# Masked attention, then routed expert feed-forward with a residual add

A Trainium2 kernel in raw Bass, and a series of changes to it. Each change is traced through the code, then its result is given.

For each of 16 batches the kernel projects queries, splits them into three bfloat16 parts, and copies these by DMA into a ring of five `stack` buffers whose rows pair a left and a right operand. The tensor engine multiplies each stack twice, once to find the row maxima and once, with the mask and maximum rows added, to feed the exponentials. Attention results are projected, given router logits and a gate, and written to `rows_dram`. Tokens are then ranked by expert into 23 tiles, gathered through the `got` ring, passed through one expert per tile, added to x and scattered to the output.

## The inputs

The reference program's inputs, by name, type and shape:

~~~text
x: float32 [16, 128, 256]
cond_2048: float32 [16, 256]
L0_cond_Wq: float32 [128, 128]
L0_cond_Wo: float32 [128, 128]
L0_ffn_router_w: float32 [8, 256]
L0_ffn_gate_w: float32 [8, 176, 256]
L0_ffn_up_w: float32 [8, 176, 256]
L0_ffn_down_w: float32 [8, 256, 176]
~~~

## The kernel

This version passes the check below.

~~~python
from contextlib import ExitStack
import numpy as np
import concourse.bass as bass
from concourse import mybir
F32 = mybir.dt.float32
BF16 = mybir.dt.bfloat16
I32 = mybir.dt.int32
U32 = mybir.dt.uint32
ALU = mybir.AluOpType
ACT = mybir.ActivationFunctionType
AX = mybir.AxisListType
P = 128
NEG = -1e30
NH = 8
DK = P // NH
SRING = 6
LEFT = (0, 1, 2, 0, 0, 1)
RIGHT = (0, 1, 0, 1, 2, 0)
ROWS = 6 * DK
ROW_MASK = ROWS
ROW_MAX = ROW_MASK + 1
ROWS2 = ROW_MAX + 2
NSTACK = 5
NPARTS = 4
NV = 3
NX = 6
NCOND = 4
def adaln_ffn(nc, x, cond, wqT, wvT, woT, routerT, guT, dnT, out):
    B, D, T = x.shape
    E = routerT.shape[1]
    I2 = guT.shape[2]
    I = I2 // 2
    IR = I - P
    NT = T // P
    VC = 2 * DK
    HG = P // VC
    NG = NH // HG
    TOK = B * D
    NS = TOK // P + E - 1
    HL = T + E
    LG = P
    GATE = HL
    XROW = HL + 1
    ROW = XROW + T
    CX = P + E
    HOT = 11
    assert D == P and NT == 2 and B == 16
    ctx = ExitStack()
    with ctx:
        def sb(name, shape, dt=F32):
            return ctx.enter_context(nc.sbuf_tensor(name, shape, dt))
        def sem(name):
            return ctx.enter_context(nc.semaphore(name))
        def sems(name, n):
            return [sem(f"{name}{i}") for i in range(n)]
        bank = [ctx.enter_context(nc.psum_tensor(f"bank{i}", [P, 512], F32)) for i in range(8)]
        Q, VM, POST, PV = 5, 6, 7, 4
        rows_dram = nc.dram_tensor("rows_dram", [TOK, ROW], F32, kind="Internal").ap()
        ident = sb("ident", [P, P])
        ident_b = sb("ident_b", [P, P], BF16)
        turn_rt = sb("turn_rt", [P, NT, CX])
        before = sb("before", [P, P], BF16)
        ones_b = sb("ones_b", [P, P], BF16)
        iota_col = sb("iota_col", [P, P], BF16)
        iota_e = sb("iota_e", [P, E], U32)
        iota_p = sb("iota_p", [P, B, NS], BF16)
        iota_b = sb("iota_b", [P, B, NS], BF16)
        iota_s = sb("iota_s", [P, B, NS], BF16)
        fill = sb("fill", [P, E, B])
        tile_e = sb("tile_e", [1, NS, E])
        wq_sb = sb("wq_sb", [P, P])
        wv_sb = sb("wv_sb", [P, P])
        wo_sb = sb("wo_sb", [P, P])
        gu_sb = sb("gu_sb", [P, NT, E, I2])
        dn_sb = sb("dn_sb", [P, E, T])
        dn2_sb = sb("dn2_sb", [IR, E, T])
        cond_sb = sb("cond_sb", [B, T])
        mask2 = sb("mask2", [B, 2, NH, T], BF16)
        cond_all = sb("cond_all", [P, NCOND, T])
        x_sb = sb("x_sb", [P, NX, T])
        q_sb = sb("q_sb", [P, 2, T])
        qm = sb("qm", [P, 2, T])
        rest = sb("rest", [P, 2, T])
        parts = sb("parts", [P, NPARTS, 3, T], BF16)
        stack = [sb(f"stack{r}", [P, 2, NH, T], BF16) for r in range(NSTACK)]
        v_sb = sb("v_sb", [P, NV, NT, NH, VC])
        row_max = sb("row_max", [P, 2, NT, NH])
        max_parts = sb("max_parts", [P, 2, NT, 2, NH], BF16)
        max_rows = sb("max_rows", [2 * NH, 2, T], BF16)
        probs = sb("probs", [P, NH, NT, T])
        pv_sb = sb("pv_sb", [P, NG, T])
        rsum = sb("rsum", [P, NT * NH])
        ctx_sb = sb("ctx_sb", [P, NT, P])
        cx_sb = sb("cx_sb", [P, HL])
        h_sb = sb("h_sb", [P, 3, XROW])
        top = sb("top", [P, 2, E])
        best = sb("best", [P, 2, E], U32)
        gap = sb("gap", [P, B])
        gap_e = sb("gap_e", [P, B])
        gap_1 = sb("gap_1", [P, B])
        onehot = sb("onehot", [P, B, E], BF16)
        earlier = sb("earlier", [P, B + 1, E], BF16)
        filled = sb("filled", [P, E, B])
        tiles = sb("tiles", [P, E])
        tiles_to = sb("tiles_to", [P, E])
        one_e = sb("one_e", [P, E])
        start = sb("start", [P, E])
        start_of = sb("start_of", [P, B, E])
        first_tile = sb("first_tile", [P, B])
        rank_of = sb("rank_of", [P, B, E])
        rank = sb("rank", [P, B])
        rank_i = sb("rank_i", [P, B], I32)
        hi_i = sb("hi_i", [P, B], I32)
        lo_i = sb("lo_i", [P, B], I32)
        rank_hi = sb("rank_hi", [P, B])
        hi = sb("hi", [P, B])
        lo = sb("lo", [P, B])
        lo_hot = sb("lo_hot", [P, B, P], BF16)
        hi_hot = sb("hi_hot", [P, B, NS], BF16)
        cols = sb("cols", [P, B, 2, NS], BF16)
        table = sb("table", [P, NS])
        token = sb("token", [P, NS])
        empty = sb("empty", [P, NS])
        take_i = sb("take_i", [P, NS], I32)
        put_i = sb("put_i", [P, NS], I32)
        expert_cmp = sb("expert_cmp", [1, NS, E])
        expert_f = sb("expert_f", [1, NS])
        expert_i = sb("expert_i", [1, NS], I32)
        got = [sb(f"got{r}", [P, ROW]) for r in range(SRING)]
        gotT = sb("gotT", [P, 2, NT, P])
        silu = sb("silu", [P, 2, I])
        act_sb = sb("act_sb", [P, 2, I])
        actT = sb("actT", [P, 2, NT, P])
        y_sb = [sb(f"y_sb{r}", [P, T]) for r in range(SRING)]
        consts_made = sem("consts_made")
        iotas_made = sem("iotas_made")
        rows_made = sem("rows_made")
        values_made = sem("values_made")
        turn_made = sem("turn_made")
        cond_in = sem("cond_in")
        cond_all_in = sems("cond_all_in", NCOND)
        x_in = sems("x_in", NX)
        wq_in = sem("wq_in")
        wv_in = sem("wv_in")
        wo_in = sem("wo_in")
        router_in = sem("router_in")
        experts_in = sem("experts_in")
        mask_made = sem("mask_made")
        x_out = sem("x_out")
        q_done = sem("q_done")
        q_copied = sem("q_copied")
        qm_made = sem("qm_made")
        part0_made = sem("part0_made")
        rest_made = sem("rest_made")
        parts_made = sem("parts_made")
        first_masked = sem("first_masked")
        first_hi = sem("first_hi")
        first_rest = sem("first_rest")
        first_parts = sem("first_parts")
        stack_in = sems("stack_in", NSTACK)
        mask_in = sems("mask_in", NSTACK)
        v_done = sem("v_done")
        v_copied = sem("v_copied")
        s1_done = sem("s1_done")
        max_done = sem("max_done")
        max_hi_made = sem("max_hi_made")
        max_lo_made = sem("max_lo_made")
        max_turned = sem("max_turned")
        max_copied = sem("max_copied")
        max_in = sems("max_in", 2)
        s2_done = sem("s2_done")
        exp_done = sem("exp_done")
        pv_done = sem("pv_done")
        pv_copied = sem("pv_copied")
        pvT_done = sem("pvT_done")
        recip_done = sem("recip_done")
        norm_done = sem("norm_done")
        cx_done = sem("cx_done")
        cx_copied = sem("cx_copied")
        h_done = sem("h_done")
        h_copied = sem("h_copied")
        h_out = sems("h_out", 3)
        top_made = sem("top_made")
        gap_made = sem("gap_made")
        best_made = sem("best_made")
        onehot_made = sem("onehot_made")
        gap_exp = sem("gap_exp")
        gap_added = sem("gap_added")
        gate_made = sem("gate_made")
        added = sem("added")
        route_step = sem("route_step")
        ranks_done = sem("ranks_done")
        cols_made = sem("cols_made")
        lo_made = sem("lo_made")
        lo_hot_made = sem("lo_hot_made")
        rest_hot_made = sem("rest_hot_made")
        table_done = sem("table_done")
        take_made = sem("take_made")
        put_made = sem("put_made")
        experts_found = sem("experts_found")
        got_in = sems("got_in", SRING)
        g_turned = sem("g_turned")
        g_copied = sem("g_copied")
        gu_done = sem("gu_done")
        silu_done = sem("silu_done")
        act_done = sem("act_done")
        a_turned = sem("a_turned")
        a_copied = sem("a_copied")
        dn_done = sem("dn_done")
        y_done = sem("y_done")
        y_out = sems("y_out", SRING)
        N_EXPERT_DMAS = 14
        STEPS = B + 4
        def there(b):
            return 0 <= b < B
        block = ctx.enter_context(nc.Block())
        @block.gpsimd
        def _(pool):
            g = nc.gpsimd
            g.memset(ident[:, :], 0.0).then_inc(consts_made, 1)
            pool.wait_ge(consts_made, 1)
            g.affine_select(out=ident[:, :], in_=ident[:, :], compare_op=ALU.not_equal, fill=1.0, base=0,
                            pattern=[[-1, P]], channel_multiplier=1).then_inc(consts_made, 1)
            g.memset(v_sb[:, :, :, :, :], 0.0).then_inc(values_made, 1)
            pool.wait_ge(values_made, 1)
            g.memset(v_sb[:, :, :, :, DK:DK + 1], 1.0).then_inc(values_made, 1)
            pool.wait_ge(consts_made, 2)
            g.tensor_copy(ident_b[:, :], ident[:, :]).then_inc(consts_made, 1)
            g.tensor_copy(turn_rt[:, 0, 0:P], ident[:, :]).then_inc(turn_made, 1)
            g.tensor_copy(turn_rt[:, 1, E:CX], ident[:, :]).then_inc(turn_made, 1)
            def make_parts(b):
                k, r = b % 2, b % NPARTS
                pool.wait_ge(q_copied, b)
                pool.wait_ge(cond_all_in[b % NCOND], 16 * (b // NCOND + 1))
                if b == 2:
                    pool.wait_ge(first_parts, 2)
                g.tensor_tensor(qm[:, k, :], q_sb[:, k, :], cond_all[:, b % NCOND, :], ALU.mult).then_inc(qm_made, 1)
                pool.wait_ge(qm_made, b)
                if b >= NPARTS:
                    old = b - NPARTS
                    pool.wait_ge(stack_in[old % NSTACK], 16 * 12 * (old // NSTACK + 1))
                g.tensor_copy(parts[:, r, 0, :], qm[:, k, :]).then_inc(part0_made, 1)
                pool.wait_ge(part0_made, b)
                g.tensor_tensor(rest[:, k, :], qm[:, k, :], parts[:, r, 0, :], ALU.subtract).then_inc(rest_made, 1)
                g.tensor_tensor(parts[:, r, 1, :], qm[:, k, :], parts[:, r, 0, :], ALU.subtract).then_inc(parts_made, 1)
                pool.wait_ge(rest_made, b)
                pool.wait_ge(parts_made, 2 * b - 1)
                g.tensor_tensor(parts[:, r, 2, :], rest[:, k, :], parts[:, r, 1, :], ALU.subtract).then_inc(parts_made, 1)
            def split_max(b):
                k = b % 2
                pool.wait_ge(max_done, NH * (b + 1))
                if b >= 2:
                    pool.wait_ge(max_turned, b - 1)
                g.tensor_copy(max_parts[:, k, :, 0, :], row_max[:, k, :, :]).then_inc(max_hi_made, 1)
                pool.wait_ge(max_hi_made, b + 1)
                g.tensor_tensor(max_parts[:, k, :, 1, :], row_max[:, k, :, :], max_parts[:, k, :, 0, :],
                                ALU.subtract).then_inc(max_lo_made, 1)
            def add_tokens(b):
                pool.wait_ge(onehot_made, b + 1)
                if b > 0:
                    pool.wait_ge(added, b)
                g.tensor_tensor(earlier[:, b + 1, :], earlier[:, b, :], onehot[:, b, :], ALU.add).then_inc(added, 1)
            def add_gap(b):
                pool.wait_ge(gap_exp, b + 1)
                g.tensor_scalar(gap_1[:, b:b + 1], gap_e[:, b:b + 1], 1.0, None, ALU.add).then_inc(gap_added, 1)
            def iota(ap, pattern, base=0, per_partition=0):
                g.iota(ap, pattern, base=base, channel_multiplier=per_partition,
                       allow_small_or_imprecise_dtypes=True).then_inc(iotas_made, 1)
            make_parts(1)
            make_parts(2)
            g.memset(one_e[:, :], 1.0).then_inc(iotas_made, 1)
            g.memset(earlier[:, 0, :], 0.0).then_inc(iotas_made, 1)
            iota(iota_e[:, :], [[1, E]])
            for s in range(STEPS):
                if there(s - 1):
                    split_max(s - 1)
                if there(s + 3):
                    make_parts(s + 3)
                if there(s - 4):
                    add_tokens(s - 4)
                    add_gap(s - 4)
                if s == 1:
                    g.memset(before[:, :], 1.0).then_inc(consts_made, 1)
                    g.memset(ones_b[:, :], 1.0).then_inc(consts_made, 1)
                    pool.wait_ge(consts_made, 5)
                    g.affine_select(out=before[:, :], in_=before[:, :], compare_op=ALU.is_gt, fill=0.0, base=0,
                                    pattern=[[1, P]], channel_multiplier=-1).then_inc(consts_made, 1)
                    iota(iota_col[:, :], [[1, P]])
                if s == 2:
                    iota(iota_p[:, :, :], [[0, B], [0, NS]], 0, 1)
                if s == 3:
                    iota(iota_b[:, :, :], [[1, B], [0, NS]], 1)
                if s == 4:
                    iota(iota_s[:, :, :], [[0, B], [1, NS]])
                if s == 5:
                    iota(fill[:, :, :], [[0, E], [P, B]])
                    iota(tile_e[:, :, :], [[1, NS], [0, E]])
                    pool.wait_ge(iotas_made, 9)
            pool.wait_ge(lo_made, 1)
            for b in range(HOT, B):
                g.tensor_scalar(lo_hot[:, b, :], iota_col[:, :], lo[:, b:b + 1], None, ALU.is_equal).then_inc(rest_hot_made, 1)
            for k in range(3):
                pool.wait_ge(h_out[k], 16 * len(range(k, B, 3)))
            pool.wait_ge(x_out, 16 * B)
            pool.wait_ge(take_made, 1)
            out_rows = out.rearrange("b d t -> (b d) t")
            for n in range(NS + SRING):
                c, m = n % SRING, n - SRING
                if m >= 0:
                    pool.wait_ge(y_done, m + 1)
                    if m == 0:
                        pool.wait_ge(put_made, 1)
                    g.indirect_dma_start(out_rows, bass.IndirectOffsetOnAxis(ap=put_i[:, m:m + 1], axis=0),
                                         y_sb[c][:, :], None, bounds_check=TOK - 1,
                                         oob_is_err=False).then_inc(y_out[c], 16)
                if n < NS:
                    g.indirect_dma_start(got[c][:, :], None, rows_dram[:, :],
                                         bass.IndirectOffsetOnAxis(ap=take_i[:, n:n + 1], axis=0)).then_inc(got_in[c], 16)
            for c in range(SRING):
                pool.wait_ge(y_out[c], 16 * len(range(c, NS, SRING)))
        def load_x(eng, b):
            if b >= NX:
                eng.wait_ge(v_done, b - NX + 1)
            eng.dma_start(x_sb[:, b % NX, :], x[b]).then_inc(x_in[b % NX], 16)
        def load_cond(eng, b):
            if b == NCOND:
                eng.wait_ge(first_masked, 1)
            elif b > NCOND:
                eng.wait_ge(qm_made, b - NCOND)
            eng.dma_start(cond_all[:, b % NCOND, :], cond[b:b + 1, :].to_broadcast([P, T])).then_inc(cond_all_in[b % NCOND], 16)
        def stack_part(eng, b, side, slot):
            part = (LEFT, RIGHT)[side][slot]
            eng.dma_start(stack[b % NSTACK][slot * DK:(slot + 1) * DK, side, :, :],
                          parts[:, b % NPARTS, part, :]).then_inc(stack_in[b % NSTACK], 16)
        def need_parts(eng, b):
            if b == 0:
                eng.wait_ge(first_parts, 2)
            else:
                eng.wait_ge(parts_made, 2 * b)
            if b >= NSTACK:
                eng.wait_ge(s2_done, NH * (b - NSTACK + 1))
        def stack_first(eng, side):
            eng.wait_ge(first_hi, 1)
            for slot in range(6):
                if (LEFT, RIGHT)[side][slot] == 0:
                    stack_part(eng, 0, side, slot)
            for part in (1, 2):
                eng.wait_ge(first_parts, part)
                for slot in range(6):
                    if (LEFT, RIGHT)[side][slot] == part:
                        stack_part(eng, 0, side, slot)
        @block.sync
        def _(sp):
            def read_mask(b):
                k = b % NSTACK
                if b == 0:
                    sp.wait_ge(mask_made, 2)
                if b < NSTACK:
                    sp.wait_ge(rows_made, b + 1)
                sp.dma_start(stack[k][ROW_MASK:ROW_MASK + 1, :, :, :], mask2[b:b + 1, :, :, :]).then_inc(mask_in[k], 16)
            def stack_parts(b):
                need_parts(sp, b)
                for slot in range(6):
                    stack_part(sp, b, 0, slot)
                for slot in range(2):
                    stack_part(sp, b, 1, slot)
            def write_row(b):
                sp.wait_ge(gate_made, b + 1)
                sp.dma_start(rows_dram[b * P:(b + 1) * P, 0:XROW], h_sb[:, b % 3, :]).then_inc(h_out[b % 3], 16)
            def write_x(b):
                sp.dma_start(rows_dram[b * P:(b + 1) * P, XROW:ROW], x[b]).then_inc(x_out, 16)
            def load_experts(i):
                if i < 8:
                    k, e = i // 4, i % 4 * 2
                    sp.dma_start(gu_sb[:, k, e:e + 2, :],
                                 guT[e:e + 2, k * P:(k + 1) * P, :].rearrange("e p i -> p e i")).then_inc(experts_in, 16)
                elif i < 12:
                    e = (i - 8) * 2
                    sp.dma_start(dn_sb[:, e:e + 2, :], dnT[e:e + 2, 0:P, :].rearrange("e i t -> i e t")).then_inc(experts_in, 16)
                else:
                    e = (i - 12) * 4
                    sp.dma_start(dn2_sb[:, e:e + 4, :], dnT[e:e + 4, P:I, :].rearrange("e i t -> i e t")).then_inc(experts_in, 16)
            for b in range(4):
                load_x(sp, b)
            stack_first(sp, 0)
            stack_parts(1)
            read_mask(0)
            read_mask(1)
            sp.dma_start(wo_sb[:, :], woT).then_inc(wo_in, 16)
            sp.dma_start(turn_rt[:, 0, P:CX], routerT[0:P, :]).then_inc(router_in, 16)
            sp.dma_start(turn_rt[:, 1, 0:E], routerT[P:2 * P, :]).then_inc(router_in, 16)
            for s in range(STEPS):
                if there(s + 2):
                    stack_parts(s + 2)
                    read_mask(s + 2)
                if there(s + 4):
                    load_x(sp, s + 4)
                    load_cond(sp, s + 4)
                if there(s - 5):
                    write_row(s - 5)
                if there(s - 2):
                    write_x(s - 2)
                if 0 <= s - 2 < N_EXPERT_DMAS:
                    load_experts(s - 2)
            write_row(B - 1)
        @block.tensor
        def _(pe):
            t_ = nc.tensor
            def project_q(b):
                pe.wait_ge(x_in[b % NX], 16 * (b // NX + 1))
                if b == 0:
                    pe.wait_ge(wq_in, 16)
                elif b == 1:
                    pe.wait_ge(first_masked, 1)
                else:
                    pe.wait_ge(q_copied, b - 1)
                t_.matmul(bank[Q][:, 0:T], wq_sb[:, :], x_sb[:, b % NX, :], start=True, stop=True).then_inc(q_done, 1)
            def project_v(b):
                if b == 0:
                    pe.wait_ge(wv_in, 16)
                else:
                    pe.wait_ge(max_copied, b)
                for k in range(NT):
                    mm = t_.matmul(bank[VM][:, T + k * P:T + (k + 1) * P], x_sb[:, b % NX, k * P:(k + 1) * P], wv_sb[:, :],
                                   start=True, stop=True)
                mm.then_inc(v_done, 1)
            def turn_max(b):
                pe.wait_ge(max_lo_made, b + 1)
                pe.wait_ge(v_copied, b + 1)
                if b == 0:
                    pe.wait_ge(consts_made, 3)
                to = bank[VM][:, :].bitcast(BF16)
                for q in range(NT):
                    mm = t_.transpose(to[0:2 * NH, q * P:(q + 1) * P],
                                      max_parts[:, b % 2, q, :, :].rearrange("p a h -> p (a h)"), ident_b[:, :])
                mm.then_inc(max_turned, 1)
            def scores_for_max(b, h):
                k, n = b % NSTACK, NH * b + h
                if h == 0:
                    pe.wait_ge(stack_in[k], 16 * 12 * (b // NSTACK + 1))
                if n >= 2:
                    pe.wait_ge(max_done, n - 1)
                for q in range(NT):
                    mm = t_.matmul(bank[h % 2][:, q * T:(q + 1) * T], stack[k][0:ROWS, 0, h, q * P:(q + 1) * P],
                                   stack[k][0:ROWS, 1, h, :], start=True, stop=True)
                mm.then_inc(s1_done, 1)
            def scores_for_exp(b, h):
                k, n = b % NSTACK, NH * b + h
                if h == 0:
                    pe.wait_ge(max_in[b % 2], 16 * (b // 2 + 1))
                    pe.wait_ge(mask_in[k], 16 * (b // NSTACK + 1))
                if n >= 2:
                    pe.wait_ge(exp_done, n - 1)
                for q in range(NT):
                    mm = t_.matmul(bank[2 + h % 2][:, q * T:(q + 1) * T], stack[k][0:ROWS2, 0, h, q * P:(q + 1) * P],
                                   stack[k][0:ROWS2, 1, h, :], start=True, stop=True)
                mm.then_inc(s2_done, 1)
            def apply_probs(b, g, k):
                if k == 0:
                    pe.wait_ge(exp_done, NH * b + HG * (g + 1))
                    if g == 0:
                        pe.wait_ge(v_copied, b + 1)
                        if b > 0:
                            pe.wait_ge(pv_copied, b)
                for c in range(HG):
                    mm = t_.matmul(bank[PV][c * VC:(c + 1) * VC, g * T:(g + 1) * T], v_sb[:, b % NV, k, HG * g + c, :],
                                   probs[:, HG * g + c, k, :], start=(k == 0), stop=(k == NT - 1))
                if k == NT - 1:
                    mm.then_inc(pv_done, 1)
            def turn_products(b):
                pe.wait_ge(pv_copied, b + 1)
                if b > 0:
                    pe.wait_ge(h_copied, b)
                for q in range(NT):
                    for g in range(NG):
                        mm = t_.transpose(bank[POST][:, (q * NG + g) * P:(q * NG + g + 1) * P],
                                          pv_sb[:, g, q * P:(q + 1) * P], ident[:, :])
                mm.then_inc(pvT_done, 1)
            def turn_context(b):
                pe.wait_ge(norm_done, b + 1)
                if b == 0:
                    pe.wait_ge(router_in, 32)
                    pe.wait_ge(turn_made, 2)
                for k in range(NT):
                    mm = t_.matmul(bank[POST][:, k * P:k * P + CX], ctx_sb[:, k, :], turn_rt[:, k, :],
                                   start=(k == 0), stop=(k == NT - 1), skip_group_check=True)
                mm.then_inc(cx_done, 1)
            def project_out(b):
                pe.wait_ge(cx_copied, b + 1)
                if b == 0:
                    pe.wait_ge(wo_in, 16)
                t_.matmul(bank[POST][:, 0:HL], wo_sb[:, :], cx_sb[:, :], start=True, stop=True).then_inc(h_done, 1)
            project_q(0)
            project_q(1)
            project_q(2)
            for s in range(STEPS):
                for h in range(NH):
                    if there(s):
                        scores_for_max(s, h)
                    if there(s - 2):
                        scores_for_exp(s - 2, h)
                    if h in (0, 1) and there(s - 3):
                        apply_probs(s - 3, 1, h)
                    if h == 2:
                        if there(s - 1):
                            turn_max(s - 1)
                        if there(s + 3):
                            project_q(s + 3)
                    if h == 3 and there(s - 3):
                        turn_products(s - 3)
                    if h == 4 and there(s):
                        project_v(s)
                    if h in (5, 6) and there(s - 2):
                        apply_probs(s - 2, 0, h - 5)
                    if h == 5 and there(s - 3):
                        turn_context(s - 3)
                    if h == 7 and there(s - 3):
                        project_out(s - 3)
            pe.wait_ge(added, B)
            pe.wait_ge(consts_made, 6)
            t_.matmul(bank[0][:, 0:B * E], before[:, :], onehot[:, :, :].rearrange("p b e -> p (b e)"), start=True, stop=False)
            t_.matmul(bank[0][:, 0:B * E], ones_b[:, :], earlier[:, 0:B, :].rearrange("p b e -> p (b e)"), start=False, stop=True)
            t_.matmul(bank[1][:, 0:E], ones_b[:, :], earlier[:, B, :], start=True, stop=True).then_inc(ranks_done, 1)
            pe.wait_ge(cols_made, 1)
            order = list(range(HOT, B)) + list(range(HOT))
            pe.wait_ge(rest_hot_made, B - HOT)
            for b in order:
                if b < HOT:
                    pe.wait_ge(lo_hot_made, b + 1)
                mm = t_.matmul(bank[2][:, 0:2 * NS], lo_hot[:, b, :], cols[:, b, :, :].rearrange("p a s -> p (a s)"),
                               start=(b == order[0]), stop=(b == order[-1]))
            mm.then_inc(table_done, 1)
            pe.wait_ge(experts_found, 1)
            pe.wait_ge(experts_in, 16 * N_EXPERT_DMAS)
            def expert_of(n):
                return pe.value_load(expert_i[0:1, n:n + 1], min_val=0, max_val=E - 1)
            def turn_got(n):
                c = n % SRING
                pe.wait_ge(got_in[c], 16 * (n // SRING + 1))
                if n > 0:
                    pe.wait_ge(g_copied, n)
                for k in range(NT):
                    at = k * (P + E)
                    mm = t_.transpose(bank[0][:, k * P:(k + 1) * P], got[c][:, at:at + P], ident[:, :])
                mm.then_inc(g_turned, 1)
            def gate_up(n, e):
                m2 = n % 2
                pe.wait_ge(g_copied, n + 1)
                if n >= 2:
                    pe.wait_ge(act_done, n - 1)
                for k in range(NT):
                    mm = t_.matmul(bank[1 + m2][:, 0:I2], gotT[:, m2, k, :],
                                   gu_sb[:, k, bass.ds(e, 1), :].rearrange("p a i -> p (a i)"),
                                   start=(k == 0), stop=(k == NT - 1))
                mm.then_inc(gu_done, 1)
            def turn_act(n):
                m2 = n % 2
                pe.wait_ge(act_done, n + 1)
                if n > 0:
                    pe.wait_ge(a_copied, n)
                t_.transpose(bank[3][:, 0:P], act_sb[:, m2, 0:P], ident[:, :])
                t_.transpose(bank[3][0:IR, P:2 * P], act_sb[:, m2, P:I], ident[:, :]).then_inc(a_turned, 1)
            def down(n, e):
                m2 = n % 2
                pe.wait_ge(a_copied, n + 1)
                if n >= 2:
                    pe.wait_ge(y_done, n - 1)
                t_.matmul(bank[4 + m2][:, 0:T], actT[:, m2, 0, :],
                          dn_sb[:, bass.ds(e, 1), :].rearrange("p a t -> p (a t)"), start=True, stop=False)
                t_.matmul(bank[4 + m2][:, 0:T], actT[0:IR, m2, 1, :],
                          dn2_sb[:, bass.ds(e, 1), :].rearrange("p a t -> p (a t)"),
                          start=False, stop=True).then_inc(dn_done, 1)
            for n in range(NS + 3):
                if n >= 1 and n - 1 < NS:
                    e_up = expert_of(n - 1)
                if n >= 3:
                    e_down = expert_of(n - 3)
                if n < NS:
                    turn_got(n)
                if n >= 1 and n - 1 < NS:
                    gate_up(n - 1, e_up)
                if n >= 2 and n - 2 < NS:
                    turn_act(n - 2)
                if n >= 3:
                    down(n - 3, e_down)
        @block.scalar
        def _(act):
            a = nc.scalar
            def copy_q(b):
                act.wait_ge(q_done, b + 1)
                if b >= 3:
                    act.wait_ge(qm_made, b - 2)
                a.copy(q_sb[:, b % 2, :], bank[Q][:, 0:T]).then_inc(q_copied, 1)
            def copy_v(b):
                act.wait_ge(v_done, b + 1)
                if b == 0:
                    act.wait_ge(values_made, 2)
                if b >= NV:
                    act.wait_ge(pv_done, NG * (b - NV + 1))
                a.copy(v_sb[:, b % NV, :, :, 0:DK],
                       bank[VM][:, T:2 * T].rearrange("p (k h c) -> p k h c", k=NT, h=NH)).then_inc(v_copied, 1)
            def exponential(b, h):
                act.wait_ge(s2_done, NH * b + h + 1)
                if h % HG == 0 and b > 0:
                    act.wait_ge(pv_done, NG * (b - 1) + h // HG + 1)
                a.activation(probs[:, h, :, :].rearrange("p k t -> p (k t)"), bank[2 + h % 2][:, 0:NT * T], ACT.Exp,
                             scale=float(DK) ** -0.5).then_inc(exp_done, 1)
            def copy_products(b):
                act.wait_ge(pv_done, NG * (b + 1))
                if b > 0:
                    act.wait_ge(pvT_done, b)
                a.copy(pv_sb[:, :, :].rearrange("p g t -> p (g t)"), bank[PV][:, :]).then_inc(pv_copied, 1)
            def copy_context(b):
                act.wait_ge(cx_done, b + 1)
                if b > 0:
                    act.wait_ge(h_done, b)
                a.copy(cx_sb[:, :], bank[POST][:, 0:HL]).then_inc(cx_copied, 1)
            def copy_hidden(b):
                act.wait_ge(h_done, b + 1)
                if b >= 3:
                    act.wait_ge(h_out[b % 3], 16 * (b // 3))
                a.copy(h_sb[:, b % 3, 0:HL], bank[POST][:, 0:HL]).then_inc(h_copied, 1)
            def exp_gap(b):
                act.wait_ge(gap_made, b + 1)
                a.activation(gap_e[:, b:b + 1], gap[:, b:b + 1], ACT.Exp).then_inc(gap_exp, 1)
            def write_max(b):
                k = b % 2
                act.wait_ge(max_copied, b + 1)
                act.dma_start(stack[b % NSTACK][ROW_MAX:ROW_MAX + 2, 1, :, :], max_rows[:, k, :]).then_inc(max_in[k], 16)
            act.dma_start(wq_sb[:, :], wqT).then_inc(wq_in, 16)
            load_cond(act, 0)
            load_cond(act, 1)
            load_cond(act, 2)
            act.dma_start(wv_sb[:, :], wvT).then_inc(wv_in, 16)
            load_cond(act, 3)
            act.dma_start(cond_sb[:, :], cond).then_inc(cond_in, 16)
            copy_q(1)
            stack_first(act, 1)
            copy_q(2)
            need_parts(act, 1)
            for slot in range(2, 6):
                stack_part(act, 1, 1, slot)
            for s in range(STEPS):
                for h in range(NH):
                    if there(s - 2):
                        exponential(s - 2, h)
                    if h % 2 == 0 and there(s + 2):
                        if h == 0:
                            need_parts(act, s + 2)
                        stack_part(act, s + 2, 1, 2 + h // 2)
                    if h == 0 and there(s - 4):
                        copy_hidden(s - 4)
                    if h == 1 and there(s - 3):
                        copy_products(s - 3)
                    if h == 2 and there(s + 3):
                        copy_q(s + 3)
                    if h == 3 and there(s - 1):
                        write_max(s - 1)
                    if h == 4 and there(s - 4):
                        exp_gap(s - 4)
                    if h == 5 and there(s):
                        copy_v(s)
                    if h == 6 and there(s - 3):
                        copy_context(s - 3)
            act.wait_ge(gap_exp, B)
            a.activation(silu[:, 0, 0:B], gap[:, :], ACT.Silu)
            for n in range(NS + 3):
                if n < NS:
                    act.wait_ge(g_turned, n + 1)
                    if n >= 2:
                        act.wait_ge(gu_done, n - 1)
                    a.copy(gotT[:, n % 2, :, :].rearrange("p k s -> p (k s)"), bank[0][:, 0:2 * P]).then_inc(g_copied, 1)
                m = n - 1
                if 0 <= m < NS:
                    act.wait_ge(gu_done, m + 1)
                    if m >= 2:
                        act.wait_ge(act_done, m - 1)
                    a.activation(silu[:, m % 2, :], bank[1 + m % 2][:, 0:I], ACT.Silu).then_inc(silu_done, 1)
                m = n - 2
                if 0 <= m < NS:
                    act.wait_ge(a_turned, m + 1)
                    if m >= 2:
                        act.wait_ge(dn_done, m - 1)
                    a.copy(actT[:, m % 2, 0, :], bank[3][:, 0:P])
                    a.copy(actT[0:IR, m % 2, 1, :], bank[3][0:IR, P:2 * P]).then_inc(a_copied, 1)
        @block.vector
        def _(dve):
            v = nc.vector
            minus_pair = float(np.frombuffer(np.array([0xBF80BF80], np.uint32).tobytes(), np.float32)[0])
            def minus_rows(k):
                v.memset(stack[k][ROW_MASK:P, 0, :, :].rearrange("p h t -> p (h t)").bitcast(F32), minus_pair).then_inc(rows_made, 1)
            minus_rows(0)
            dve.wait_ge(q_done, 1)
            dve.wait_ge(cond_all_in[0], 16)
            v.tensor_tensor(qm[:, 0, :], bank[Q][:, 0:T], cond_all[:, 0, :], ALU.mult).then_inc(first_masked, 1)
            dve.wait_ge(first_masked, 1)
            v.tensor_copy(parts[:, 0, 0, :], qm[:, 0, :]).then_inc(first_hi, 1)
            dve.wait_ge(first_hi, 1)
            v.tensor_tensor(rest[:, 0, :], qm[:, 0, :], parts[:, 0, 0, :], ALU.subtract).then_inc(first_rest, 1)
            v.tensor_tensor(parts[:, 0, 1, :], qm[:, 0, :], parts[:, 0, 0, :], ALU.subtract).then_inc(first_parts, 1)
            dve.wait_ge(first_rest, 1)
            dve.wait_ge(first_parts, 1)
            v.tensor_tensor(parts[:, 0, 2, :], rest[:, 0, :], parts[:, 0, 1, :], ALU.subtract).then_inc(first_parts, 1)
            for k in range(1, NSTACK):
                minus_rows(k)
            dve.wait_ge(cond_in, 16)
            all_heads = cond_sb[:, :].rearrange("b (o t) -> b o t", o=1).to_broadcast([B, NH, T])
            v.tensor_scalar(mask2[:, 0, :, :], all_heads, -NEG, NEG, ALU.mult, ALU.add).then_inc(mask_made, 1)
            v.tensor_copy(mask2[:, 1, :, :], all_heads).then_inc(mask_made, 1)
            def reduce_max(b, h):
                dve.wait_ge(s1_done, NH * b + h + 1)
                if h == 0 and b >= 2:
                    dve.wait_ge(max_lo_made, b - 1)
                v.tensor_reduce(row_max[:, b % 2, :, h:h + 1],
                                bank[h % 2][:, 0:NT * T].rearrange("p (q k) -> p q k", q=NT), AX.X, ALU.max).then_inc(max_done, 1)
            def copy_max(b):
                dve.wait_ge(max_turned, b + 1)
                if b >= 2:
                    dve.wait_ge(max_in[b % 2], 16 * (b // 2))
                v.tensor_copy(max_rows[:, b % 2, :], bank[VM][:, :].bitcast(BF16)[0:2 * NH, 0:T]).then_inc(max_copied, 1)
            def normalize(b):
                dve.wait_ge(pvT_done, b + 1)
                if b > 0:
                    dve.wait_ge(cx_done, b)
                pv = bank[POST][:, :].rearrange("p (g c) -> p g c", c=VC)
                v.reciprocal(rsum[:, :], pv[:, :, DK]).then_inc(recip_done, 1)
                dve.wait_ge(recip_done, b + 1)
                v.tensor_tensor(ctx_sb[:, :, :].rearrange("p k (h c) -> p (k h) c", h=NH), pv[:, :, 0:DK],
                                rsum[:, :].rearrange("p (g o) -> p g o", o=1).to_broadcast([P, NT * NH, DK]),
                                ALU.mult).then_inc(norm_done, 1)
            def logits_of(b):
                return h_sb[:, b % 3, LG:LG + E]
            def find_top(b):
                dve.wait_ge(h_copied, b + 1)
                v.max(out=top[:, b % 2, :], in_=logits_of(b)).then_inc(top_made, 1)
            def find_best(b):
                dve.wait_ge(top_made, b + 1)
                v.tensor_tensor(gap[:, b:b + 1], top[:, b % 2, 1:2], top[:, b % 2, 0:1], ALU.subtract).then_inc(gap_made, 1)
                v.max_index(out=best[:, b % 2, :], in_max=top[:, b % 2, :], in_values=logits_of(b)).then_inc(best_made, 1)
            def mark_best(b):
                dve.wait_ge(best_made, b + 1)
                if b == 0:
                    dve.wait_ge(iotas_made, 3)
                v.tensor_tensor(onehot[:, b, :], iota_e[:, :], best[:, b % 2, 0:1].to_broadcast([P, E]),
                                ALU.is_equal).then_inc(onehot_made, 1)
            def make_gate(b):
                dve.wait_ge(gap_added, b + 1)
                v.reciprocal(h_sb[:, b % 3, GATE:GATE + 1], gap_1[:, b:b + 1]).then_inc(gate_made, 1)
            for s in range(STEPS):
                for h in range(NH):
                    if there(s):
                        reduce_max(s, h)
                    if h == 1 and there(s - 4):
                        find_top(s - 4)
                    if h == 2 and there(s - 1):
                        copy_max(s - 1)
                    if h == 3 and there(s - 4):
                        find_best(s - 4)
                        mark_best(s - 4)
                    if h == 4 and there(s - 3):
                        normalize(s - 3)
                    if h == 6 and there(s - 4):
                        make_gate(s - 4)
            marked = [0]
            def mark(ins):
                marked[0] += 1
                ins.then_inc(route_step, 1)
                return marked[0]
            def need(step):
                dve.wait_ge(route_step, step)
            def per_token(ap, n):
                return ap.rearrange("p (b o) -> p b o", o=1).to_broadcast([P, B, n])
            dve.wait_ge(iotas_made, 9)
            dve.wait_ge(ranks_done, 1)
            is_filled = mark(v.tensor_tensor(filled[:, :, :], bank[1][:, 0:E].rearrange("p (e o) -> p e o", o=1).to_broadcast([P, E, B]),
                                             fill[:, :, :], ALU.is_gt))
            is_rank_of = mark(v.tensor_tensor(rank_of[:, :, :], bank[0][:, 0:B * E].rearrange("p (b e) -> p b e", b=B),
                                              onehot[:, :, :], ALU.mult))
            need(is_filled)
            is_tiles = mark(v.tensor_reduce(tiles[:, :], filled[:, :, :], AX.X, ALU.add))
            need(is_rank_of)
            is_rank = mark(v.tensor_reduce(rank[:, :], rank_of[:, :, :], AX.X, ALU.add))
            need(is_tiles)
            is_tiles_to = mark(v.tensor_tensor_scan(tiles_to[:, :], one_e[:, :], tiles[:, :], 0.0, ALU.mult, ALU.add))
            need(is_rank)
            is_rank_i = mark(v.tensor_copy(rank_i[:, :], rank[:, :]))
            need(is_tiles_to)
            is_start = mark(v.tensor_tensor(start[:, :], tiles_to[:, :], tiles[:, :], ALU.subtract))
            need(is_rank_i)
            is_lo_i = mark(v.tensor_scalar(lo_i[:, :], rank_i[:, :], P - 1, None, ALU.bitwise_and))
            is_hi_i = mark(v.tensor_scalar(hi_i[:, :], rank_i[:, :], 7, None, ALU.logical_shift_right))
            need(is_start)
            is_start_of = mark(v.tensor_tensor(start_of[:, :, :], start[:, :].rearrange("p (o e) -> p o e", o=1).to_broadcast([P, B, E]),
                                               onehot[:, :, :], ALU.mult))
            need(is_lo_i)
            v.tensor_copy(lo[:, :], lo_i[:, :]).then_inc(lo_made, 1)
            need(is_hi_i)
            mark(v.tensor_copy(rank_hi[:, :], hi_i[:, :]))
            need(is_start_of)
            is_first = mark(v.tensor_reduce(first_tile[:, :], start_of[:, :, :], AX.X, ALU.add))
            need(is_first)
            is_hi = mark(v.tensor_tensor(hi[:, :], first_tile[:, :], rank_hi[:, :], ALU.add))
            need(is_hi)
            is_hot = mark(v.tensor_tensor(hi_hot[:, :, :], iota_s[:, :, :], per_token(hi[:, :], NS), ALU.is_equal))
            dve.wait_ge(lo_made, 1)
            for b in range(HOT):
                v.tensor_scalar(lo_hot[:, b, :], iota_col[:, :], lo[:, b:b + 1], None, ALU.is_equal).then_inc(lo_hot_made, 1)
                if b == 0:
                    need(is_hot)
                    v.tensor_tensor(cols[:, :, 0, :], hi_hot[:, :, :], iota_b[:, :, :], ALU.mult)
                    v.tensor_tensor(cols[:, :, 1, :], hi_hot[:, :, :], iota_p[:, :, :], ALU.mult).then_inc(cols_made, 1)
            to_b = tiles_to[0:1, :].rearrange("p (o e) -> p o e", o=1).to_broadcast([1, NS, E])
            is_cmp = mark(v.tensor_tensor(expert_cmp[:, :, :], tile_e[:, :, :], to_b, ALU.is_ge))
            need(is_cmp)
            is_expert = mark(v.tensor_reduce(expert_f[:, :], expert_cmp[:, :, :], AX.X, ALU.add))
            need(is_expert)
            v.tensor_scalar(expert_i[:, :], expert_f[:, :], float(E - 1), None, ALU.min).then_inc(experts_found, 1)
            dve.wait_ge(table_done, 1)
            need(mark(v.tensor_scalar(table[:, :], bank[2][:, 0:NS], float(P), -float(P), ALU.mult, ALU.add)))
            need(mark(v.tensor_tensor(token[:, :], table[:, :], bank[2][:, NS:2 * NS], ALU.add)))
            v.tensor_scalar(take_i[:, :], token[:, :], 0.0, None, ALU.max).then_inc(take_made, 1)
            need(mark(v.tensor_scalar(empty[:, :], token[:, :], 0.0, float(2 * TOK), ALU.is_lt, ALU.mult)))
            v.tensor_tensor(put_i[:, :], token[:, :], empty[:, :], ALU.add).then_inc(put_made, 1)
            for n in range(NS + 3):
                m = n - 1
                if 0 <= m < NS:
                    dve.wait_ge(silu_done, m + 1)
                    if m >= 2:
                        dve.wait_ge(a_turned, m - 1)
                    dve.wait_ge(got_in[m % SRING], 16 * (m // SRING + 1))
                    v.scalar_tensor_tensor(out=act_sb[:, m % 2, :], in0=silu[:, m % 2, :], scalar=got[m % SRING][:, GATE:GATE + 1],
                                           in1=bank[1 + m % 2][:, I:I2], op0=ALU.mult, op1=ALU.mult).then_inc(act_done, 1)
                m = n - 3
                if 0 <= m < NS:
                    c = m % SRING
                    dve.wait_ge(dn_done, m + 1)
                    if m >= SRING:
                        dve.wait_ge(y_out[c], 16 * (m // SRING))
                    v.tensor_tensor(y_sb[c][:, :], bank[4 + m % 2][:, 0:T], got[c][:, XROW:ROW], ALU.add).then_inc(y_done, 1)
def kernel(x, cond_2048, L0_cond_Wq, L0_cond_Wo, L0_ffn_router_w, L0_ffn_gate_w, L0_ffn_up_w, L0_ffn_down_w):
    import numpy as np
    import concourse.bacc as bacc
    from concourse import mybir as mb
    from concourse.bass_utils import run_bass_kernel_spmd as run
    dk = L0_cond_Wq.shape[0] // NH
    wqT = np.asarray(L0_cond_Wq).reshape(NH, dk, -1).transpose(2, 1, 0).reshape(-1, NH * dk)
    data = {
        "x": x, "cond": cond_2048, "wqT": wqT, "wvT": np.asarray(L0_cond_Wq).T, "woT": L0_cond_Wo.T, "routerT": L0_ffn_router_w.T,
        "guT": np.concatenate([L0_ffn_gate_w.transpose(0, 2, 1), L0_ffn_up_w.transpose(0, 2, 1)], axis=2),
        "dnT": L0_ffn_down_w.transpose(0, 2, 1),
    }
    nc = bacc.Bacc("TRN2", target_bir_lowering=False, num_devices=1)
    arrays, args = {}, []
    for name, a in data.items():
        a = np.ascontiguousarray(a)
        arrays[f"in_{name}"] = a
        args.append(nc.dram_tensor(f"in_{name}", a.shape, mb.dt.from_np(a.dtype), kind="ExternalInput").ap())
    args.append(nc.dram_tensor("out_0", x.shape, mb.dt.from_np(x.dtype), kind="ExternalOutput").ap())
    adaln_ffn(nc, *args)
    r = run(nc, [arrays], core_ids=[0])
    return r.results[0]["out_0"]
~~~

## The check

Each version is built for the chip and then run in the instruction-level simulator with its race detector on. The run must end, and the outputs must be finite and agree with the reference within bounds. A version can fail by a data race (a PSUM bank conflict among them), a semaphore race, a deadlock, NaN or inf, wrong values, a read of memory that it has not written, or a refusal by the build. The simulator fills memory that was never written with NaN and refuses most reads of bytes that still belong to an earlier tile.

## Change 1, to the kernel above

~~~diff
--- before.py
+++ after.py
@@ -330,7 +330,7 @@
             eng.dma_start(cond_all[:, b % NCOND, :], cond[b:b + 1, :].to_broadcast([P, T])).then_inc(cond_all_in[b % NCOND], 16)
         def stack_part(eng, b, side, slot):
             part = (LEFT, RIGHT)[side][slot]
-            eng.dma_start(stack[b % NSTACK][slot * DK:(slot + 1) * DK, side, :, :],
+            eng.dma_start(stack[b % NSTACK][slot:ROWS:6, side, :, :],
                           parts[:, b % NPARTS, part, :]).then_inc(stack_in[b % NSTACK], 16)
         def need_parts(eng, b):
             if b == 0:
@@ -384,18 +384,19 @@
                 load_x(sp, b)
             stack_first(sp, 0)
             stack_parts(1)
-            read_mask(0)
-            read_mask(1)
             sp.dma_start(wo_sb[:, :], woT).then_inc(wo_in, 16)
             sp.dma_start(turn_rt[:, 0, P:CX], routerT[0:P, :]).then_inc(router_in, 16)
             sp.dma_start(turn_rt[:, 1, 0:E], routerT[P:2 * P, :]).then_inc(router_in, 16)
             for s in range(STEPS):
-                if there(s + 2):
-                    stack_parts(s + 2)
-                    read_mask(s + 2)
                 if there(s + 4):
                     load_x(sp, s + 4)
                     load_cond(sp, s + 4)
+                if there(s + 2):
+                    stack_parts(s + 2)
+                    if s == 0:
+                        read_mask(0)
+                        read_mask(1)
+                    read_mask(s + 2)
                 if there(s - 5):
                     write_row(s - 5)
                 if there(s - 2):
~~~

The change interleaves the six slots over the stack rows with a stride of 6, puts load_x and load_cond ahead of stack_parts in each sync step, and moves read_mask(0) and read_mask(1) into step 0. Two things are to be checked: whether both sides of stack hold matching parts in each row below ROWS, and whether every wait in the reordered sync queue can be met by work already issued.

`stack_part` writes rows `slot:ROWS:6`: slot 0 takes rows 0, 6, ..., 90 and slot 5 takes 5, 11, ..., 95. The six sets have 16 rows each and together cover 0 to 95. `side` selects only the second axis, so row slot + 6d holds part `LEFT[slot]` on side 0 and `RIGHT[slot]` on side 1, both from source partitions 8d to 8d + 7. The matmul over `0:ROWS` therefore sums the same products in another row order.

In sync step s, `load_x(sp, s + 4)` waits for `v_done` s - 1, given in tensor step s - 2, whose newest stack was issued in sync step s - 4. `load_cond` waits for `qm_made` s, which `make_parts(s)` gives in Pool step s - 3 or ahead of Pool's loop, or for `first_masked` in step 0. From step 3 on `stack_parts(s + 2)` itself waits for tensor step s - 1, so the loads ask for nothing later; the stacks of tensor steps 0 and 1 are issued ahead of the sync loop.

In step 0 `stack_parts(2)` needs `parts_made` 4, made ahead of Pool's loop. `read_mask(0)` then waits for `mask_made` 2 before any read of `mask2`, and `mask_in[0]` is first awaited in tensor step 2.

Verdict: it passes the check.

Result: the version passed the check.

## Change 2, on top of change 1

~~~diff
--- before.py
+++ after.py
@@ -13,7 +13,7 @@
 NEG = -1e30
 NH = 8
 DK = P // NH
-SRING = 6
+SRING = 8
 LEFT = (0, 1, 2, 0, 0, 1)
 RIGHT = (0, 1, 0, 1, 2, 0)
 ROWS = 6 * DK
@@ -388,15 +388,12 @@
             sp.dma_start(turn_rt[:, 0, P:CX], routerT[0:P, :]).then_inc(router_in, 16)
             sp.dma_start(turn_rt[:, 1, 0:E], routerT[P:2 * P, :]).then_inc(router_in, 16)
             for s in range(STEPS):
+                if there(s + 2):
+                    stack_parts(s + 2)
+                    read_mask(s + 2)
                 if there(s + 4):
                     load_x(sp, s + 4)
                     load_cond(sp, s + 4)
-                if there(s + 2):
-                    stack_parts(s + 2)
-                    if s == 0:
-                        read_mask(0)
-                        read_mask(1)
-                    read_mask(s + 2)
                 if there(s - 5):
                     write_row(s - 5)
                 if there(s - 2):
@@ -571,19 +568,18 @@
                 t_.matmul(bank[4 + m2][:, 0:T], actT[0:IR, m2, 1, :],
                           dn2_sb[:, bass.ds(e, 1), :].rearrange("p a t -> p (a t)"),
                           start=False, stop=True).then_inc(dn_done, 1)
+            experts = [expert_of(0)]
             for n in range(NS + 3):
-                if n >= 1 and n - 1 < NS:
-                    e_up = expert_of(n - 1)
-                if n >= 3:
-                    e_down = expert_of(n - 3)
                 if n < NS:
                     turn_got(n)
                 if n >= 1 and n - 1 < NS:
-                    gate_up(n - 1, e_up)
+                    gate_up(n - 1, experts[n - 1])
+                if n + 1 < NS:
+                    experts.append(expert_of(n + 1))
                 if n >= 2 and n - 2 < NS:
                     turn_act(n - 2)
                 if n >= 3:
-                    down(n - 3, e_down)
+                    down(n - 3, experts[n - 3])
         @block.scalar
         def _(act):
             a = nc.scalar
~~~

The change sets SRING to 8, puts stack_parts and read_mask ahead of the loads in each sync step, removes the step-0 read_mask(0) and read_mask(1), and loads expert indices one tile ahead into a list. Two things are to be checked: whether mask_in reaches the count that scores_for_exp awaits for every batch, and whether each value in experts stays valid until down uses it.

`scores_for_exp` waits for 16 on `mask_in[0]` for batch 0. With `read_mask(0)` gone, the first increment comes from `read_mask(5)` in sync step 3, behind `stack_parts(5)`. That call waits for `s2_done` 8, which `scores_for_exp` of batch 0 must give, so a circle closes in step 3.

Entry 0 of `experts` is loaded ahead of the loop and each later entry n is appended in iteration n - 1; entry n is used by `gate_up` in n + 1 and by `down` in n + 3. Each entry is a separate list value and the indices match.

An earlier fault lies in step 0. Inside `read_mask`, `sp.wait_ge(mask_made, 2)` stands under `if b == 0:`. The first mask read is now `read_mask(2)`, which waits only for `rows_made` 3. The vector engine gives that count with `minus_rows(2)`; it still has `minus_rows(3)`, `minus_rows(4)` and the wait on `cond_in` before its two writes of `mask2`. The DMA reads `mask2[2:3]` with nothing ordering it after the write. Step 0 comes before step 3, so this race is met before the circle.

Verdict: it fails with a data race.

Result: the version failed with a data race.

~~~text
RaceCondition: Single-core race (core 0)
READ(mask2) without proper synchronization with prior op WRITE(mask2) which is DVE instruction #11, but this READ is only synchronized with DVE instructions through #8. The current op is SDMA packets on HWDGE queue of SP (qSPDynamicHW) engines 0,1,2,3,4,5,6,7,8,9,10,11,12,13,14,15 (#29 on engine 0).
Prior Instruction I-4347 : DVE TensorScalarPtr wait:S[cond_in]>=16 out=[dt.bfloat16@mask2_set:[[4096, 16], [1, 2048]]] in=[dt.float32@cond_sb_set:[[256, 16], [0, 8], [1, 256]], 1000000000000000000000000000000, -1000000000000000000000000000000] op0=AluOpType.mult reverse0=False op1=AluOpType.add reverse1=False apply_transpose=False is_tensor_scalar_addr=False is_scalar_tensor_tensor=False is_tensor_tensor_scan=False negate_second_output=False  update:S[mask_made]++1
[cut]
~~~

## Change 3, on top of change 1

~~~diff
--- before.py
+++ after.py
@@ -330,7 +330,7 @@
             eng.dma_start(cond_all[:, b % NCOND, :], cond[b:b + 1, :].to_broadcast([P, T])).then_inc(cond_all_in[b % NCOND], 16)
         def stack_part(eng, b, side, slot):
             part = (LEFT, RIGHT)[side][slot]
-            eng.dma_start(stack[b % NSTACK][slot:ROWS:6, side, :, :],
+            eng.dma_start(stack[b % NSTACK][slot * DK:(slot + 1) * DK, side, :, :],
                           parts[:, b % NPARTS, part, :]).then_inc(stack_in[b % NSTACK], 16)
         def need_parts(eng, b):
             if b == 0:
~~~

The change returns the destination of stack_part to a contiguous block of DK rows per slot and keeps the rest of the sync queue as it was. Two things are to be checked: whether the six blocks fill rows 0 to ROWS with the same pairing of LEFT and RIGHT parts on both sides, and whether stack_first and stack_parts still write only rows outside those of minus_rows and read_mask.

`stack_part` writes rows `slot * DK:(slot + 1) * DK` with `DK` 16: slot 0 takes 0 to 15, slot 5 takes 80 to 95, and the six blocks fill exactly 0 to 95. The block depends on the slot alone, so block `slot` holds part `LEFT[slot]` on side 0 and `RIGHT[slot]` on side 1. Row 16 * slot + d comes from source partitions 8d to 8d + 7 on both sides, which pairs the same dimension d.

`stack_first` issues slots in part order, 0, 3, 4, 1, 5, 2 on side 0 and 0, 2, 5, 1, 3, 4 on side 1, yet each lands in its own block. Sync and scalar together issue 12 DMAs for a batch, 192 increments, as `scores_for_max` awaits.

`minus_rows` fills rows 96 to 127 of side 0, and `read_mask` writes row 96, both past row 95, the last that stack parts touch. For the first five batches `read_mask` waits for `rows_made` b + 1, which puts its row after the fill. `read_mask(0)` in step 0 waits for `mask_made` 2 ahead of every mask read.

Verdict: it passes the check.

Result: the version passed the check.

## Change 4, on top of change 1

~~~diff
--- before.py
+++ after.py
@@ -388,6 +388,9 @@
             sp.dma_start(turn_rt[:, 0, P:CX], routerT[0:P, :]).then_inc(router_in, 16)
             sp.dma_start(turn_rt[:, 1, 0:E], routerT[P:2 * P, :]).then_inc(router_in, 16)
             for s in range(STEPS):
+                if there(s + 2):
+                    stack_parts(s + 2)
+                    read_mask(s + 2)
                 if there(s + 4):
                     load_x(sp, s + 4)
                     load_cond(sp, s + 4)
~~~

The change adds a call of stack_parts(s + 2) and read_mask(s + 2) at the head of each sync step, ahead of load_x and load_cond, and leaves the later calls in place. Two things are to be checked: whether the count awaited on stack_in means that all writes into that stack buffer have landed, and whether every read_mask is issued after mask_made shows mask2 complete.

Each sync step now calls `stack_parts(s + 2)` twice. One call issues eight DMAs and the scalar engine adds four, so a batch from 2 on sends 20 DMAs, or 320 increments, to its `stack_in`. `scores_for_max` waits for 192 for batch 2. The sixteen sync DMAs alone give 256, so the wait can pass while slots 2 to 5 of side 1 are still missing. The count no longer means a full buffer.

In `read_mask`, `sp.wait_ge(mask_made, 2)` stands under `if b == 0:`, and `read_mask(0)` sits in the later block of step 0. The new head issues `read_mask(2)` ahead of it, behind `parts_made` 4 and `rows_made` 3 but no wait on `mask_made`. The vector engine signals `rows_made` 3 with `minus_rows(2)`, then runs `minus_rows(3)` and `minus_rows(4)`, waits for `cond_in`, and only then writes `mask2`.

The DMA from `mask2[2:3]` is thus unordered against that write: a data race. It stands before the second `stack_parts(2)` in the sync queue, so it is met before the miscount.

Verdict: it fails with a data race.

Result: the version failed with a data race.

~~~text
RaceCondition: Single-core race (core 0)
READ(mask2) without proper synchronization with prior op WRITE(mask2) which is DVE instruction #11, but this READ is only synchronized with DVE instructions through #8. The current op is SDMA packets on HWDGE queue of SP (qSPDynamicHW) engines 0,1,2,3,4,5,6,7,8,9,10,11,12,13,14,15 (#29 on engine 0).
Prior Instruction I-4711 : DVE TensorScalarPtr wait:S[cond_in]>=16 out=[dt.bfloat16@mask2_set:[[4096, 16], [1, 2048]]] in=[dt.float32@cond_sb_set:[[256, 16], [0, 8], [1, 256]], 1000000000000000000000000000000, -1000000000000000000000000000000] op0=AluOpType.mult reverse0=False op1=AluOpType.add reverse1=False apply_transpose=False is_tensor_scalar_addr=False is_scalar_tensor_tensor=False is_tensor_tensor_scan=False negate_second_output=False  update:S[mask_made]++1
[cut]
~~~

## Change 5, to the kernel above

This one passes the check and is taken as given; a later change starts from it.

~~~diff
--- before.py
+++ after.py
@@ -13,7 +13,7 @@
 NEG = -1e30
 NH = 8
 DK = P // NH
-SRING = 6
+SRING = 8
 LEFT = (0, 1, 2, 0, 0, 1)
 RIGHT = (0, 1, 0, 1, 2, 0)
 ROWS = 6 * DK
~~~

## Change 6, on top of change 5

This one passes the check and is taken as given; later changes start from it.

~~~diff
--- before.py
+++ after.py
@@ -330,7 +330,7 @@
             eng.dma_start(cond_all[:, b % NCOND, :], cond[b:b + 1, :].to_broadcast([P, T])).then_inc(cond_all_in[b % NCOND], 16)
         def stack_part(eng, b, side, slot):
             part = (LEFT, RIGHT)[side][slot]
-            eng.dma_start(stack[b % NSTACK][slot * DK:(slot + 1) * DK, side, :, :],
+            eng.dma_start(stack[b % NSTACK][slot:ROWS:6, side, :, :],
                           parts[:, b % NPARTS, part, :]).then_inc(stack_in[b % NSTACK], 16)
         def need_parts(eng, b):
             if b == 0:
@@ -570,19 +570,16 @@
                 t_.matmul(bank[4 + m2][:, 0:T], actT[0:IR, m2, 1, :],
                           dn2_sb[:, bass.ds(e, 1), :].rearrange("p a t -> p (a t)"),
                           start=False, stop=True).then_inc(dn_done, 1)
+            experts = [expert_of(n) for n in range(NS)]
             for n in range(NS + 3):
-                if n >= 1 and n - 1 < NS:
-                    e_up = expert_of(n - 1)
-                if n >= 3:
-                    e_down = expert_of(n - 3)
                 if n < NS:
                     turn_got(n)
                 if n >= 1 and n - 1 < NS:
-                    gate_up(n - 1, e_up)
+                    gate_up(n - 1, experts[n - 1])
                 if n >= 2 and n - 2 < NS:
                     turn_act(n - 2)
                 if n >= 3:
-                    down(n - 3, e_down)
+                    down(n - 3, experts[n - 3])
         @block.scalar
         def _(act):
             a = nc.scalar
~~~

## Change 7, on top of change 6

~~~diff
--- before.py
+++ after.py
@@ -384,8 +384,6 @@
                 load_x(sp, b)
             stack_first(sp, 0)
             stack_parts(1)
-            read_mask(0)
-            read_mask(1)
             sp.dma_start(wo_sb[:, :], woT).then_inc(wo_in, 16)
             sp.dma_start(turn_rt[:, 0, P:CX], routerT[0:P, :]).then_inc(router_in, 16)
             sp.dma_start(turn_rt[:, 1, 0:E], routerT[P:2 * P, :]).then_inc(router_in, 16)
@@ -396,6 +394,12 @@
                 if there(s + 4):
                     load_x(sp, s + 4)
                     load_cond(sp, s + 4)
+                if there(s + 2):
+                    stack_parts(s + 2)
+                    if s == 0:
+                        read_mask(0)
+                        read_mask(1)
+                    read_mask(s + 2)
                 if there(s - 5):
                     write_row(s - 5)
                 if there(s - 2):
@@ -570,12 +574,14 @@
                 t_.matmul(bank[4 + m2][:, 0:T], actT[0:IR, m2, 1, :],
                           dn2_sb[:, bass.ds(e, 1), :].rearrange("p a t -> p (a t)"),
                           start=False, stop=True).then_inc(dn_done, 1)
-            experts = [expert_of(n) for n in range(NS)]
+            experts = [expert_of(0)]
             for n in range(NS + 3):
                 if n < NS:
                     turn_got(n)
                 if n >= 1 and n - 1 < NS:
                     gate_up(n - 1, experts[n - 1])
+                if n + 1 < NS:
+                    experts.append(expert_of(n + 1))
                 if n >= 2 and n - 2 < NS:
                     turn_act(n - 2)
                 if n >= 3:
~~~

The change removes the early read_mask(0) and read_mask(1), adds a block after the loads in each sync step with stack_parts, read_mask and those two calls, and loads expert indices one tile ahead. Two things are to be checked: whether the count awaited on stack_in covers every write into that stack buffer, and whether the wait on mask_made precedes every read of mask2.

The head of each sync step already calls `stack_parts(s + 2)`, and the new block calls it again. Two calls of eight DMAs plus four from the scalar engine make 20 DMAs for a batch from 2 on, or 320 increments. `scores_for_max` waits for 192 for batch 2, which the sixteen sync DMAs exceed with 256 even when none of the scalar engine's four has landed. That wait no longer covers every write.

The wait `sp.wait_ge(mask_made, 2)` runs only in `read_mask(0)`, which now follows the loads and the second `stack_parts(2)` of step 0. The head of step 0 issues `read_mask(2)` first, with `rows_made` 3 as its wait. On the vector queue `rows_made` 3 comes from `minus_rows(2)`; `minus_rows(3)`, `minus_rows(4)` and the wait on `cond_in` still precede the `v.tensor_scalar` that writes `mask2[:, 0, :, :]`.

So the DMA reads row 2 of `mask2` with no order after its write, and can copy unwritten bytes into row 96 of `stack[2]`. This read precedes the second `stack_parts(2)` in the queue, so the race is met before the miscount.

Verdict: it fails with a data race.

Result: the version failed with a data race.

~~~text
RaceCondition: Single-core race (core 0)
READ(mask2) without proper synchronization with prior op WRITE(mask2) which is DVE instruction #11, but this READ is only synchronized with DVE instructions through #8. The current op is SDMA packets on HWDGE queue of SP (qSPDynamicHW) engines 0,1,2,3,4,5,6,7,8,9,10,11,12,13,14,15 (#29 on engine 0).
Prior Instruction I-4506 : DVE TensorScalarPtr wait:S[cond_in]>=16 out=[dt.bfloat16@mask2_set:[[4096, 16], [1, 2048]]] in=[dt.float32@cond_sb_set:[[256, 16], [0, 8], [1, 256]], 1000000000000000000000000000000, -1000000000000000000000000000000] op0=AluOpType.mult reverse0=False op1=AluOpType.add reverse1=False apply_transpose=False is_tensor_scalar_addr=False is_scalar_tensor_tensor=False is_tensor_tensor_scan=False negate_second_output=False  update:S[mask_made]++1
[cut]
~~~
